# A change to a kernel

A Trainium2 kernel in raw Bass. Each change is traced through the code before it is run; then its result is given, and at the end why.

## The inputs

The reference program's inputs, by name, type and shape:

~~~text
L0_attn_x: float32 [4, 1024, 128]
L0_attn_Wq: float32 [128, 128]
L0_attn_bq: float32 [128]
L0_attn_Wk: float32 [128, 128]
L0_attn_bk: float32 [128]
L0_attn_Wv: float32 [64, 128]
L0_attn_bv: float32 [64]
L0_attn_Wqv: float32 [512, 128]
L0_attn_bqv: float32 [512]
L0_attn_Ws: float32 [1, 40]
L0_attn_bs: float32 [1]
L0_attn_Wf: float32 [128, 128]
L0_attn_bf: float32 [128]
L0_attn_Wr1: float32 [256, 128]
L0_attn_br1: float32 [256]
L0_attn_Wr2: float32 [128, 256]
L0_attn_br2: float32 [128]
L0_attn_g1: float32 [128]
L0_attn_b1: float32 [128]
L0_attn_g2: float32 [128]
L0_attn_b2: float32 [128]
L0_ffn_W1: float32 [512, 128]
L0_ffn_b1: float32 [512]
L0_ffn_W2: float32 [128, 512]
L0_ffn_b2: float32 [128]
~~~

## The kernel

This version passes the check below. Parts that the changes do not touch are left out, as marked.

~~~python
import numpy as np
import concourse.bass as bass
from concourse import mybir
from contextlib import ExitStack
FP32 = mybir.dt.float32
BF16 = mybir.dt.bfloat16
ALU = mybir.AluOpType
ACT = mybir.ActivationFunctionType
AX = mybir.AxisListType
ds = bass.ds
BATCH, SEQ, DIM = 4, 1024, 128
HEADS, HD, R, QK = 16, 8, 8, 32
HIDDEN, FF = 2 * DIM, 4 * DIM
P = 128
TB = SEQ // P
TILES = BATCH * TB
U = BATCH * HEADS
SLOTS = 4
GROUPS = U // SLOTS
GPB = HEADS // SLOTS
VW = R * HD
# ... lines 22 to 38 left out
def spread(ap, n):
    return ap.unsqueeze(2).to_broadcast([ap.shape[0], ap.shape[1], n])
def again(ap, n):
    return ap.unsqueeze(1).to_broadcast([ap.shape[0], n, ap.shape[1]])
class Resident:
    def __init__(self, nc, ctx):
        def sb(name, shape, dtype=FP32):
            return ctx.enter_context(nc.sbuf_tensor(name, shape, dtype))
# ... lines 47 to 49 left out
        self.qs = sb("qs_all", [P, TILES, HEADS])
# ... lines 51 to 66 left out
    def load(self, sp, u, b, slot):
        sp.dma_start(self.k_op[slot][0:PROD_ROWS, :], self.k_parts[ds(u, 1)].rearrange("u c d s -> u (c d) s")
                     .to_broadcast([PARTS, PARTS * HD, SEQ])).then_inc(self.operands_in[slot], DMA)
        for m in range(PARTS):
            sp.dma_start(self.q_op[slot][m * PARTS * HD:(m + 1) * PARTS * HD, :],
                         self.q_parts[m, ds(u, 1)].to_broadcast([PARTS, HD, SEQ])).then_inc(self.operands_in[slot], DMA)
        sp.dma_start(self.v_op[slot][:, :, :], self.v[:, ds(b * TB, TB), :]).then_inc(self.operands_in[slot], DMA)
class Projections:
    def __init__(self, nc, ctx, res, name, ring, turned, qk, v):
        def sb(what, shape, dtype=FP32):
            return [ctx.enter_context(nc.sbuf_tensor(f"{name}_{what}{r}", shape, dtype)) for r in range(ring)]
        self.banks = len(turned)
        def sem(what):
            return ctx.enter_context(nc.semaphore(f"{name}_{what}"))
        self.nc, self.res, self.ring = nc, res, ring
# ... lines 82 to 85 left out
        self.shift = sb("shift", [P, 2, PAIR])
# ... lines 87 to 96 left out
        self.part_ready = [sem(f"part{c}_ready") for c in range(PARTS)]
        self.rest_ready, self.biased = sem("rest_ready"), sem("biased")
        self.stored = sem("stored")
        self.stood = sem("stood")
# ... lines 101 to 108 left out
    def stats(self, dve, n, tile, which):
        src = (self.res.x, self.res.y)[which]
        if which == 1:
            dve.wait_ge(self.y_ready, n + 1).then_inc(self.stood, 1)
        for c in range(PAIR):
            last = self.nc.vector.bn_stats(self.stats_buf[self.at(n)][:, which, c, :],
                                           src[:, ds(tile + c, 1), :].rearrange("p t d -> p (t d)"))
        last.then_inc(self.stats_done, 1)
    def moments(self, dve, n, which):
        dve.wait_ge(self.stats_done, 2 * n + which + 1).then_inc(self.stood, 1)
# ... lines 119 to 123 left out
        for c in range(PAIR):
            mean, var = m[:, which, c, 0:1], m[:, which, c, 1:2]
            self.nc.vector.tensor_scalar(mean, mean, -1.0, None, ALU.mult)
            last = self.nc.vector.tensor_scalar(var, var, EPS, None, ALU.add)
        last.then_inc(self.var_ready, 1)
    def normalize(self, act, n, tile, which):
        res, a = self.res, self.at(n)
        if which == 1:
            self.wait_left(act, self.z_turned, n)
        act.wait_ge(self.rstd_ready, 2 * n + which + 1).then_inc(self.stood, 1)
        for c in range(PAIR):
            src = (res.x, res.y)[which][:, ds(tile + c, 1), :].rearrange("p t d -> p (t d)")
            dst = (res.y[:, ds(tile + c, 1), :].rearrange("p t d -> p (t d)") if which == 0
                   else self.z[a][:, c, :])
            last = self.nc.scalar.activation(dst, src, ACT.Identity, bias=self.shift[a][:, which, c:c + 1],
                                             scale=self.rstd[a][:, which, c:c + 1])
        last.then_inc((self.y_ready, self.z_ready)[which], 1)
    def take_values(self, dve, n, tile):
        dve.wait_ge(self.v_done, n + 1)
        tiles = self.v_bank[self.bank_at(n)][:, 0:PAIR_COLS].rearrange("p (c w) -> p c w", w=P)
        self.nc.vector.tensor_tensor(self.res.v[:, ds(tile, PAIR), :], tiles[:, :, 0:VW],
                                     again(self.res.rows[:, R_BV:R_BV + VW], PAIR), ALU.add)
        self.nc.vector.tensor_tensor(self.res.qs[:, ds(tile, PAIR), :], tiles[:, :, VW:VW + HEADS],
                                     again(self.res.qs_bias[:, :], PAIR), ALU.add).then_inc(self.v_ready, 1)
    def rest(self, engine, n, c):
# ... lines 149 to 152 left out
        engine.tensor_tensor(dst, self.full[a][:, :, :], self.parts[a][:, 2 - c, :, :], ALU.subtract).then_inc(done, 1)
    def rstd_of(self, pool, n, which):
        pool.wait_ge(self.var_ready, 2 * n + which + 1)
        a, done = self.at(n), 2 * n + which + 1
        m, rstd, shift = self.moment[a], self.rstd[a][:, which, :], self.shift[a][:, which, :]
# ... lines 158 to 160 left out
        pool.tensor_tensor(shift, m[:, which, :, 0], rstd, ALU.mult).then_inc(self.rstd_ready, 1)
    def add_biases(self, pool, n, tile):
        res = self.res
        pool.wait_ge(self.z_ready, n + 1).then_inc(self.stood, 1)
        for all_, row in ((res.y, R_BF), (res.x, R_BR2)):
            t = all_[:, ds(tile, PAIR), :]
            pool.tensor_tensor(t, t, again(res.rows[:, row:row + DIM], PAIR), ALU.add).then_inc(self.biased, 1)
# ... lines 168 to 204 left out
    def part(self, act, n, c):
# ... lines 206 to 212 left out
    def store(self, queue, n, pair, q, k, stored):
        queue.wait_ge(self.part_ready[2], n + 1)
        heads, cols = ds(pair // (TB // PAIR) * HEADS, HEADS), ds(pair % (TB // PAIR) * PAIR_COLS, PAIR_COLS)
# ... lines 216 to 220 left out
            queue.dma_start(self.res.k_parts[heads, c, :, cols], parts[:, c, 1, :]).then_inc(stored, DMA)
class Mixing:
    def __init__(self, nc, ctx, res):
        def sb(name, shape, dtype=FP32):
            return ctx.enter_context(nc.sbuf_tensor(name, shape, dtype))
        def sem(name):
            return ctx.enter_context(nc.semaphore(name))
        self.nc, self.res = nc, res
        self.mix_in = sb("mix_in", [P, 2, TB, SLOTS, VW])
        self.product = sb("product", [P, TB * SLOTS, R, HD])
        self.den = sb("den", [P, TB, SLOTS])
        self.rden = sb("rden", [P, TB, SLOTS])
        self.logit = sb("logit", [P, TB * SLOTS, R])
        self.top = sb("top", [P, TB * SLOTS])
        self.total = sb("total", [P, TB * SLOTS])
        self.turn_bank = None
        self.mix_in_ready, self.den_turned = sem("mix_in_ready"), sem("den_turned")
        self.den_ready, self.rden_ready = sem("den_ready"), sem("rden_ready")
        self.logit_product, self.logit_sum, self.logit_scaled, self.logit_ready = (
            sem("logit_product"), sem("logit_sum"), sem("logit_scaled"), sem("logit_ready"))
        self.top_ready, self.logit_shifted, self.mix_exp = sem("top_ready"), sem("logit_shifted"), sem("mix_exp")
        self.total_ready, self.rtotal_ready, self.norm_ready, self.weight_ready = (
            sem("total_ready"), sem("rtotal_ready"), sem("norm_ready"), sem("weight_ready"))
        self.mixed, self.att_done = sem("mixed"), sem("att_done")
        self.stood = sem("stood_pool")
    def step(self, dve, G, b, g, what, first=0, end=TB):
        part = slice(first * SLOTS, end * SLOTS)
        flat = lambda x: x[:, :, :].rearrange("p e s -> p (e s)")
        if what == "denominators":
            dve.wait_ge(self.den_turned, G + 1)
            sums = self.turn_bank[:, :].rearrange("p (e k s) -> p e s k", k=2, s=32)[:, :, 0:SLOTS, :]
            self.nc.vector.tensor_reduce(self.den[:, :, :], sums, AX.X, ALU.add).then_inc(self.den_ready, 1)
            dve.wait_ge(self.den_ready, G + 1)
            self.nc.vector.reciprocal(flat(self.rden), flat(self.den)).then_inc(self.rden_ready, 1)
        elif what == "logit sums":
# ... lines 256 to 280 stand in the diff
                                         ALU.add).then_inc(self.total_ready, 1)
        elif what == "normalizers":
            dve.wait_ge(self.total_ready, G + 1)
            self.nc.vector.reciprocal(self.total[:, :], self.total[:, :]).then_inc(self.rtotal_ready, 1)
# ... lines 285 to 294 stand in the diff
                self.res.att[:, ds(b * TB + first, end - first), ds(g * SLOTS * HD, SLOTS * HD)]
                .rearrange("p e (s d) -> p e s d", d=HD),
# ... lines 297 to 302 stand in the diff
        pool.wait_ge(self.mix_in_ready, SLOTS * G + SLOTS)
        pool.wait_ge(self.att_done, G + 1).then_inc(self.stood, 1)
        pool.tensor_tensor(
            self.product[:, :, :, :].rearrange("p m r d -> p (m r) d"), self.values_of(G),
            again(self.res.rows[:, R_WS + QK:R_WS + QK + HD], TB * SLOTS * R),
            ALU.mult).then_inc(self.logit_product, 1)
    def mix(self, pool, G):
        pool.wait_ge(self.weight_ready, G + 1).then_inc(self.stood, 1)
        pool.tensor_tensor(
            self.product[:, :, :, :].rearrange("p m r d -> p (m r) d"), self.values_of(G),
            spread(self.logit[:, :, :].rearrange("p m r -> p (m r)"), HD),
            ALU.mult).then_inc(self.mixed, 1)
    def exps(self, act, G):
        act.wait_ge(self.logit_shifted, G + 1)
        self.nc.scalar.activation(self.logit[:, :, :], self.logit[:, :, :], ACT.Exp).then_inc(self.mix_exp, 1)
class FeedForwardWeights:
    def __init__(self, nc, ctx, res):
        def sb(name, shape, dtype=FP32):
            return ctx.enter_context(nc.sbuf_tensor(name, shape, dtype))
        def sem(name):
            return ctx.enter_context(nc.semaphore(name))
        self.nc, self.res = nc, res
        self.wr1_n, self.wr2_n = sb("wr1_n", [P, HIDDEN // P, DIM]), sb("wr2_n", [P, HIDDEN])
        self.w1_n, self.w2_n = sb("w1_n", [P, FF // P, DIM]), sb("w2_n", [P, FF])
        self.wr1T, self.wr2T = sb("wr1T", [P, HIDDEN]), sb("wr2T", [P, HIDDEN])
        self.w1T, self.w2T = sb("w1T", [P, FF]), sb("w2T", [P, FF])
        self.ones = sb("ff_ones", [P, P])
        self.absum = sb("absum", [P, 2])
        self.scale = sb("scale", [P, 2, 2])
        self.above, self.below = sb("above", [P, FF]), sb("below", [P, FF])
        self.loaded, self.turned, self.copied = sem("ff_loaded"), sem("ff_turned"), sem("ff_copied")
        self.absum_ready, self.absum_total = sem("absum_ready"), sem("absum_total")
        self.scale_ready, self.tern_step = sem("scale_ready"), sem("tern_step")
    def load(self, sp, a):
        for dst, src in ((self.w1_n[:, :, :], a["W1"].rearrange("(k p) d -> p k d", p=P)),
# ... lines 338 to 366 left out
    def sum_rows(self, dve):
        dve.wait_ge(self.copied, 2)
        for n, w in enumerate((self.w1T, self.w2T)):
            self.nc.vector.tensor_reduce(self.absum[:, n:n + 1], w[:, :], AX.X, ALU.add,
# ... lines 371 to 375 left out
    def scales(self, dve, bank):
        dve.wait_ge(self.absum_total, 1)
        v, scale = self.nc.vector, self.scale
        v.tensor_scalar(scale[:, :, 0], bank[1][:, 0:2], 1.0 / (FF * DIM), 1e-8, ALU.mult,
                        ALU.max).then_inc(self.scale_ready, 1)
        dve.wait_ge(self.scale_ready, 1)
        v.tensor_scalar(scale[:, :, 1], scale[:, :, 0], -0.5, None, ALU.mult).then_inc(self.scale_ready, 1)
        dve.wait_ge(self.scale_ready, 2)
        v.tensor_scalar(scale[:, :, 0], scale[:, :, 0], 0.5, None, ALU.mult).then_inc(self.scale_ready, 1)
    def ternary(self, dve, n):
# ... lines 386 to 393 left out
        v.tensor_tensor(above, above, below, ALU.subtract).then_inc(done, 1)
        dve.wait_ge(done, 5 * n + 3)
        v.tensor_tensor(above, above, w, ALU.subtract).then_inc(done, 1)
        dve.wait_ge(done, 5 * n + 4)
        v.tensor_tensor(w, w, above, ALU.add).then_inc(done, 1)
def block_tiles(r, j):
    return r[:, ds(j * BLOCK_TILES, BLOCK_TILES), :]
def block_tile(r, j, c):
    return r[:, ds(j * BLOCK_TILES + c, 1), :].rearrange("p t d -> p (t d)")
# ... lines 403 to 408 left out
class BlockNorm:
    def __init__(self, nc, ctx, res, name, src):
        def sb(what, shape):
            return ctx.enter_context(nc.sbuf_tensor(f"{name}_{what}", shape, FP32))
        def sem(what):
            return ctx.enter_context(nc.semaphore(f"{name}_{what}"))
        self.nc, self.res, self.src = nc, res, src
# ... lines 416 to 421 left out
        self.stood = sem("stood")
    def moments(self, dve, j):
# ... lines 424 to 427 left out
        dve.wait_ge(self.stats_ready, j + 1).then_inc(self.stood, 1)
# ... lines 429 to 432 left out
        v.tensor_scalar(self.moment[:, :, 1], self.moment[:, :, 1], EPS, None, ALU.add).then_inc(self.var_ready, 1)
# ... lines 434 to 437 left out
    def normalize(self, dve, j):
# ... lines 439 to 441 left out
        for c in range(BLOCK_TILES):
            last = self.nc.vector.tensor_scalar(self.normed[:, c, :], block_tile(self.src, j, c),
                                                self.moment[:, c, 0:1], self.rstd[:, c:c + 1],
                                                ALU.subtract, ALU.mult)
# ... lines 446 to 449 left out
class AttentionOutput:
    def __init__(self, nc, ctx, res, mix):
        def sem(name):
            return ctx.enter_context(nc.semaphore(name))
        self.nc, self.res, self.mix = nc, res, mix
# ... lines 455 to 458 left out
        self.projected, self.x2_ready, self.stood = sem("projected"), sem("x2_ready"), sem("ff_stood")
    def copy(self, act, j):
        if not isinstance(j, int) or j > 0:
            act.wait_ge(self.turned, j).then_inc(self.stood, 1)
        if not isinstance(j, int):
            act.wait_ge(self.mix.att_done, GROUPS + (j + SEQ // HALF) // BLOCKS).then_inc(self.stood, 1)
# ... lines 465 to 477 left out
    def add(self, dve, j, bank):
        dve.wait_ge(self.projected, j + 1)
        y = block_tiles(self.res.y, j)
        self.nc.vector.tensor_tensor(y, split(bank), y, ALU.add).then_inc(self.x2_ready, 1)
        dve.wait_ge(self.x2_ready, j + 1).then_inc(self.stood, 1)
        self.norm.moments(dve, j)
def prepare(nc, res, a):
    ctx = ExitStack()
    with ctx:
        def sb(name, shape, dtype=FP32):
            return ctx.enter_context(nc.sbuf_tensor(name, shape, dtype))
        def sem(name):
            return ctx.enter_context(nc.semaphore(name))
# ... lines 491 to 498 left out
        bank = [ctx.enter_context(nc.psum_tensor(f"prep{n}", [P, HALF], FP32)) for n in range(8)]
        project = Projections(nc, ctx, res, "first", PAIRS_BEFORE, turned=bank[0:2], qk=bank[2:4], v=bank[4:6])
# ... lines 501 to 516 left out
        weights = [(wq_n[:, :], a["Wq"]), (wk_n[:, :], a["Wk"]), (wv_n[:, :], a["Wv"]),
                   (wqv_n[:, :, :], a["Wqv"].rearrange("(k p) d -> p k d", p=P))]
        for at, name, n in ((C_BQ, "bq", 1), (C_BK, "bk", 1), (C_G1, "g1", 1), (C_B1, "b1", 1),
                            (C_G2, "g2", 1), (C_B2, "b2", 1), (C_BR1, "br1", HIDDEN // P),
                            (C_FB1, "fb1", FF // P), (C_BQV, "bqv", QK * HEADS // P)):
            weights.append((cols_n[at:at + n, :], a[name].rearrange("(n p) -> n p", p=P)))
        for n in range(P // QK):
            weights.append((ws_col[n * QK:(n + 1) * QK, :], a["Ws"][0, 0:QK].rearrange("(p n) -> p n", n=1)))
# ... lines 525 to 530 left out
        def _(sp):
# ... lines 532 to 537 left out
            for dst, src in weights[0::2]:
# ... lines 539 to 581 left out
        def _(act):
            for dst, src in weights[1::2]:
# ... lines 584 to 593 left out
            for n in range(PAIRS_BEFORE + 1):
                if n + 1 < PAIRS_BEFORE:
                    project.take_turned(act, n + 1)
                if n < PAIRS_BEFORE:
                    for m in range(2):
                        project.take_qk(act, n, m)
                    project.part(act, n, 0)
                if n > 0:
                    project.part(act, n - 1, 1)
# ... lines 603 to 606 left out
        def _(pe):
            pe.wait_ge(ident_ready, 4)
            pe.wait_ge(weights_in, DMA * len(weights))
# ... lines 610 to 638 left out
        def _(dve):
            dve.memset(ones[:, :], 1.0)
            dve.memset(res.proj[:, VW + HEADS:P], 0.0).then_inc(proj_ready, 1)
            def moments(n, which):
# ... lines 643 to 655 left out
                part = moment[:, cuts[n]:cuts[n + 1], 1]
                nc.vector.tensor_scalar(part, part, EPS, None, ALU.add).then_inc(var_ready, 1)
            def normalize(n, which):
                dve.wait_ge(rstd_ready, 2 * which + n + 1)
                for t in range(cuts[n], cuts[n + 1]):
                    dst = res.y[:, t, :] if which == 0 else project.z[t // PAIR][:, t % PAIR, :]
                    last = nc.vector.tensor_scalar(dst, (res.x, res.y)[which][:, t, :], moment[:, t, 0:1],
                                                   rstd[:, t:t + 1], ALU.subtract, ALU.mult)
# ... lines 664 to 673 left out
            dve.wait_ge(weights_in, DMA * len(weights))
            dve.wait_ge(ident_ready, 4)
            nc.vector.tensor_scalar(sel[:, :], sel[:, :], ws_col[:, 0:1], None, ALU.mult).then_inc(sel_ready, 1)
# ... lines 677 to 679 left out
            for k in range(QK * HEADS // P):
                last = nc.vector.tensor_scalar(sel_b[:, k * SLOTS:(k + 1) * SLOTS], sel[:, :],
                                               res.colsT[:, C_BQV + k:C_BQV + k + 1], None, ALU.mult)
            last.then_inc(selb_ready, 1)
            dve.wait_ge(ws_summed, 1)
            nc.vector.tensor_scalar(res.proj[:, VW:VW + HEADS], bank[5][:, 0:HEADS], QK ** -0.5, None,
                                    ALU.mult).then_inc(proj_ready, 1)
# ... lines 687 to 689 left out
            nc.vector.tensor_scalar(res.qs_bias[:, :], bank[7][:, 128:128 + HEADS], QK ** -0.5,
                                    res.rows[:, R_BS:R_BS + 1], ALU.mult, ALU.add).then_inc(qsb_ready, 1)
# ... lines 692 to 697 left out
def attention(nc, res, mix, joined, ffw, a):
    ctx = ExitStack()
    with ctx:
        def sb(name, shape, dtype=FP32):
            return ctx.enter_context(nc.sbuf_tensor(name, shape, dtype))
        def pb(name, shape):
            return ctx.enter_context(nc.psum_tensor(name, shape, FP32))
        def sem(name):
            return ctx.enter_context(nc.semaphore(name))
# ... lines 707 to 732 left out
        mix_in, mix_in_ready, att_done = mix.mix_in, mix.mix_in_ready, mix.att_done
        mix.turn_bank = turn_bank
# ... lines 735 to 737 left out
        def _(sp):
# ... lines 739 to 742 left out
            def group(G, first, last, along):
                for s in range(SLOTS):
                    u = G * SLOTS + s
                    if s == 1 and not first and not last:
                        sp.wait_ge(project.stored, STORES * DMA * (G if along else PAIRS_ALONG))
                        sp.wait_ge(project.v_ready, G if along else PAIRS_ALONG)
                    if not (last and s >= 1):
                        if not (first and s == 0):
                            sp.wait_ge(pv_done, TB * u)
                        nxt = G if s < 1 else G + 1
                        res.load(sp, nxt * SLOTS + (s + 3) % SLOTS, nxt // GPB, (s + 3) % SLOTS)
# ... lines 754 to 768 left out
        def _(pe):
# ... lines 770 to 800 left out
            def denominators(u, slot):
# ... lines 802 to 816 left out
            def turn_den(G):
# ... lines 818 to 821 left out
                last.then_inc(mix.den_turned, 1)
            def group(G, first, last, along):
                for s in range(SLOTS):
                    u = G * SLOTS + s
                    before = not (first and s == 0)
                    ahead = not (last and s >= 2)
                    Gv, sv, sp_ = (G if s < 2 else G + 1), (s + 2) % SLOTS, (s - 1) % SLOTS
                    for t in range(TB):
# ... lines 830 to 836 left out
                        if t > 0:
                            if t == 1 and not (first and s < 2):
                                pe.wait_ge(mix_in_ready, u - 1)
                            values(u, s, t - 1)
                        elif before:
                            values(u - 1, sp_, TB - 1)
                        if t == 2 and not (last and s == SLOTS - 1):
                            if s == 1 and not first:
                                pe.wait_ge(mix.den_ready, G)
# ... lines 846 to 848 left out
                        if t == 6 and before:
                            if s == 1 and not first:
                                pe.wait_ge(denT_ready, G)
                            denominators(u - 1, sp_)
                            turn_out(u - 1, sp_ % 2)
                        if t == 0 and s == 1 and not first:
# ... lines 855 to 896 left out
            denominators(U - 1, SLOTS - 1)
            turn_den(GROUPS - 1)
        @block.scalar
        def _(act):
            def take_out(u, parity):
                act.wait_ge(pv_done, TB * u + TB)
                nc.scalar.activation(outT[parity][:, :], out_bank[parity][:, :], ACT.Copy).then_inc(outT_ready, 1)
            def take_turned(u, G, slot):
                act.wait_ge(out_turned, u + 1)
                nc.scalar.activation(mix_in[:, ds(G % 2, 1), :, slot, :].rearrange("p g e w -> p (g e) w"),
                                     out_bank[slot % 2][:, :].rearrange("p (e w) -> p e w", w=VW),
                                     ACT.Copy).then_inc(mix_in_ready, 1)
            def take_den(G):
                act.wait_ge(den_done, SLOTS * G + SLOTS)
                nc.scalar.activation(denT[:, :], den_bank[:, :], ACT.Copy).then_inc(denT_ready, 1)
            def take_rows(w, parity, slot_before, G_before):
                act.wait_ge(max_turned, w + 1)
                if slot_before is not None:
                    act.wait_ge(max_in[slot_before], DMA * (G_before + 1))
                nc.scalar.activation(max_rows[parity][:, :], turn_bank[0:MAX_PARTS * TB, 0:P],
                                     ACT.Copy).then_inc(max_rows_ready, 1)
            def group(G, first, last, along):
                for s in range(SLOTS):
                    u = G * SLOTS + s
                    before = not (first and s == 0)
                    for t in range(TB):
                        for h in range(2):
                            if h == 0 and before:
                                act.wait_ge(pv_done, TB * u - TB + t + 1)
                                act.wait_ge(pair_done, TB // 2 * u - TB // 2 + t // 2 + 1)
                            act.wait_ge(col_scored, 2 * TB * u + 2 * t + h + 1)
                            nc.scalar.activation(prob[:, t, h * HALF:(h + 1) * HALF], col_bank[h][:, :],
                                                 ACT.Exp).then_inc(exp_done, 1)
                        if t == 2 and not (last and s == SLOTS - 1):
                            sent = s >= 1 or not first
                            take_rows(u + 1, (s + 1) % 2, (s - 1) % SLOTS if sent else None, G if s >= 1 else G - 1)
                        if t == 1 and before:
                            take_out(u - 1, (s - 1) % 2)
                        if t == 7 and before:
                            if s == 1 and not first:
                                act.wait_ge(att_done, G)
# ... lines 938 to 944 stand in the diff
                        if along and (s, t) == (1, 2):
                            project.normalize(act, G, (G + PAIRS_BEFORE) * PAIR, 1)
                        if along and (s, t) == (1, 7):
                            project.take_turned(act, G)
                        if last and (s, t) == (2, 1):
                            ffw.take_ternary(act, row_bank)
                        if last and (s, t) == (2, 6):
                            ffw.take_relu(act, row_bank)
                        if last and (s, t) == (3, 2):
                            joined.copy(act, 0)
                        if last and (s, t) == (3, 4):
                            joined.take(act, 0, row_bank[1])
                        if along and (s, t) == (2, 5):
                            for m in range(2):
                                project.take_qk(act, G, m)
                        if along and (s, t) == (3, 0):
                            project.part(act, G, 0)
                        if along and (s, t) == (3, 4):
                            project.part(act, G, 1)
            take_rows(0, 0, None, 0)
            group(0, True, False, True)
            with act.Fori(1, PAIRS_ALONG) as G:
                group(G, False, False, True)
            with act.Fori(PAIRS_ALONG, GROUPS - 1) as G:
                group(G, False, False, False)
            group(GROUPS - 1, False, True, False)
            take_out(U - 1, 1)
            take_turned(U - 1, GROUPS - 1, SLOTS - 1)
            take_den(GROUPS - 1)
        @block.vector
        def _(dve):
            def row_max(v, parity, t, h):
                dve.wait_ge(row_scored, 2 * TB * v + 2 * t + h + 1)
                nc.vector.tensor_reduce(rowmax[:, parity, t, h:h + 1], row_bank[h][:, :], AX.X,
                                        ALU.max).then_inc(max_done, 1)
            def split_max(w, parity, step):
                reduce = nc.vector.tensor_reduce
                high, low = max_part(parity, 0), max_part(parity, 1)
                if step == 0:
                    dve.wait_ge(max_done, 2 * TB * w + 2 * TB)
                    reduce(high, rowmax[:, parity, :, :], AX.X, ALU.max)
                    reduce(pieces[:, :, 0], rowmax[:, parity, :, :], AX.X, ALU.max).then_inc(high_ready, 1)
                elif step == 1:
                    dve.wait_ge(high_ready, w + 1)
                    reduce(pieces[:, :, 1], high.unsqueeze(2), AX.X, ALU.max, negate=True).then_inc(pieces_ready, 1)
                else:
                    dve.wait_ge(pieces_ready, w + 1)
                    with nc.allow_low_precision(reason="the low part of a maximum is stored in bfloat16"):
                        reduce(low, pieces[:, :, :], AX.X, ALU.add).then_inc(max_split, 1)
            PLAN = {
# ... lines 995 to 1011 stand in the diff
                    u = G * SLOTS + s
                    before = not (first and s == 0)
                    ahead = not (last and s >= 2)
                    for t in range(TB):
                        for h in range(2):
                            if ahead:
                                row_max(u + 2, s % 2, t, h)
                            if 2 * t + h < 3 and not (last and s == SLOTS - 1):
                                split_max(u + 1, (s + 1) % 2, 2 * t + h)
                        if not first:
                            for step in PLAN.get((s, t), ()):
                                mix.step(dve, G - 1, (G - 1) // GPB, (G - 1) % GPB, *step)
                        if last and (s, t) == (2, 2):
                            ffw.sum_rows(dve)
                        if last and (s, t) == (2, 5):
                            ffw.scales(dve, row_bank)
                        if last and (s, t) in ((2, 6), (2, 7)):
                            ffw.ternary(dve, t - 6)
                        if last and (s, t) == (3, 7):
                            joined.add(dve, 0, row_bank[0])
                        if along:
                            tile = (G + PAIRS_BEFORE) * PAIR
                            if (s, t) == (0, 0):
                                project.stats(dve, G, tile, 0)
                            elif (s, t) == (0, 1):
                                project.moments(dve, G, 0)
                            elif (s, t) == (0, 5):
                                project.stats(dve, G, tile, 1)
                            elif (s, t) == (0, 6):
                                project.moments(dve, G, 1)
                            elif (s, t) == (3, 0):
                                project.take_values(dve, G, tile)
            dve.memset(ffw.ones[:, :], 1.0)
            dve.sem_inc(att_done, 1)
            dve.memset(max_parts[:, :, :], 0.0)
            dve.memset(onehot[:, :, :], 0.0).then_inc(onehot_set, 1)
            dve.wait_ge(onehot_set, 1)
            for s in range(SLOTS):
                last = dve.memset(onehot[:, s, s:s + 1], 1.0)
            last.then_inc(onehot_set, 1)
            for v in range(2):
                for t in range(TB):
                    for h in range(2):
                        row_max(v, v, t, h)
                if v == 0:
                    for step in range(3):
                        split_max(0, 0, step)
            group(0, True, False, True)
            with dve.Fori(1, PAIRS_ALONG) as G:
                group(G, False, False, True)
            with dve.Fori(PAIRS_ALONG, GROUPS - 1) as G:
                group(G, False, False, False)
            group(GROUPS - 1, False, True, False)
            joined.norm.normalize(dve, 0)
            mix.step(dve, GROUPS - 1, BATCH - 1, GPB - 1, "denominators")
        @block.gpsimd
        def _(pool):
            def pairs(u, slot, k, known_free):
                pool.wait_ge(exp_done, 2 * TB * u + 4 * k + 4)
                if not known_free:
                    if k % 2 == 0:
                        pool.wait_ge(den_done, u - 1)
                    else:
                        pool.wait_ge(quad_in[k // 2], DMA * u)
                dst = quad[:, slot % 2, k // 2, :] if k % 2 == 0 else addend[:, k // 2, :]
                pool.tensor_tensor(dst, prob[:, 2 * k, :], prob[:, 2 * k + 1, :], ALU.add).then_inc(pair_done, 1)
            def quads(u, slot, k):
                pool.wait_ge(pair_done, TB // 2 * u + 2 * k + 2).then_inc(mix.stood, 1)
                pool.dma_start(quad[:, slot % 2, k, :], addend[:, k, :], accum_op=ALU.add).then_inc(quad_in[k], DMA)
            def group(G, first, along):
                for s in range(SLOTS):
# ... lines 1083 to 1094 stand in the diff
                            project.rstd_of(pool, G, 1)
                        if along and s == 1 and k == 2:
                            project.add_biases(pool, G, (G + PAIRS_BEFORE) * PAIR)
                        if along and s == 3 and k in (0, 2):
                            project.rest(pool, G, k // 2)
            for all_, row in ((res.y, R_BF), (res.x, R_BR2)):
                t = all_[:, 0:PAIR * PAIRS_BEFORE, :]
                pool.tensor_tensor(t, t, again(res.rows[:, row:row + DIM], PAIR * PAIRS_BEFORE), ALU.add)
            group(0, True, True)
            with pool.Fori(1, PAIRS_ALONG) as G:
                group(G, False, True)
            with pool.Fori(PAIRS_ALONG, GROUPS) as G:
                group(G, False, False)
            joined.norm.root(pool, 0)
def feed_forward(nc, res, mix, joined, ffw, out):
    ctx = ExitStack()
    with ctx:
        def sb(name, shape, dtype=FP32):
            return ctx.enter_context(nc.sbuf_tensor(name, shape, dtype))
        def sem(name):
            return ctx.enter_context(nc.semaphore(name))
        T, N = BLOCK_TILES, BLOCKS
        HT, FT = HIDDEN // P, FF // P
        LAG = 3
        G = GROUPS - 1
        norm2, norm3 = joined.norm, BlockNorm(nc, ctx, res, "norm3", res.x)
        onT, hT = sb("onT", [P, HALF]), sb("hT", [P, HT, HALF])
        x3nT, gT = sb("x3nT", [P, HALF]), sb("gT", [P, FT, HALF])
        y_out = sb("y_out", [P, T, DIM])
        psum = lambda name: ctx.enter_context(nc.psum_tensor(name, [P, HALF], FP32))
        turn_bank, turn2_bank = psum("ff_turn_bank"), psum("ff_turn2_bank")
        mid_bank, down_bank = psum("mid_bank"), psum("down_bank")
        wide = [psum(f"wide{n}") for n in range(FT)]
        hidden_done, reduced, up_done, down_done = (sem("hidden_done"), sem("reduced"), sem("up_done"),
                                                    sem("down_done"))
# ... lines 1130 to 1132 left out
        y_ready, y_stored = sem("y_ready"), sem("y_stored")
        stood = sem("fed_stood")
        block = ctx.enter_context(nc.Block())
        def live(j):
            return not isinstance(j, int) or 0 <= j < N
        def steps(engine, step, extra=None):
            for k in range(1, LAG + 1):
                step(k)
                if extra:
                    extra(k)
            with engine.Fori(LAG + 1, N) as k:
                step(k)
            for k in range(N, N + LAG):
                step(k)
        @block.sync
        def _(sp):
            rows = out.rearrange("b (t p) d -> (b t) p d", p=P)
            def step(k):
                if live(k - 3):
                    sp.wait_ge(y_ready, k - 2)
                    sp.dma_start(rows[ds((k - 3) * T, T)].rearrange("t p d -> p t d"),
                                 y_out[:, :, :]).then_inc(y_stored, DMA)
            steps(sp, step)
            sp.wait_ge(y_stored, DMA * N)
        @block.gpsimd
        def _(pool):
            def add_fb2(j):
                pool.wait_ge(norm3.ready, j + 1).then_inc(stood, 1)
                x = block_tiles(res.x, j)
                pool.tensor_tensor(x, x, again(res.rows[:, R_FB2:R_FB2 + DIM], T), ALU.add).then_inc(fb2_added, 1)
            def step(k):
                if live(k - 2):
                    norm3.root(pool, k - 2)
                if live(k):
                    norm2.root(pool, k)
# ... lines 1168 to 1174 stand in the diff
        @block.tensor
        def _(pe):
            def up(j):
                for f in range(FT):
                    if f == 0:
                        pe.wait_ge(x3nT_ready, j + 1)
                    nc.tensor.matmul(wide[f][:, :], ffw.w1T[:, f * P:(f + 1) * P], x3nT[:, :],
                                     start=True, stop=True).then_inc(up_done, 1)
            def down(j):
                pe.wait_ge(gelu_done, FT * j + FT)
                if not isinstance(j, int) or j > 0:
                    pe.wait_ge(y_ready, j)
                for c in range(T):
                    for f in range(FT):
                        last = nc.tensor.matmul(down_bank[:, c * P:(c + 1) * P], gT[:, f, c * P:(c + 1) * P],
                                                ffw.w2T[:, f * P:(f + 1) * P], start=(f == 0), stop=(f == FT - 1))
                last.then_inc(down_done, 1)
            def hidden(j):
                pe.wait_ge(onT_ready, j + 1)
                for f in range(HT):
                    nc.tensor.matmul(wide[f][:, :], ffw.wr1T[:, f * P:(f + 1) * P], onT[:, :],
                                     start=True, stop=True).then_inc(hidden_done, 1)
            def reduce(j):
                pe.wait_ge(hT_ready, HT * j + HT)
                if live(j + 1):
                    pe.wait_ge(joined.x2_ready, j + 2)
                for c in range(T):
                    for f in range(HT):
                        last = nc.tensor.matmul(mid_bank[:, c * P:(c + 1) * P], hT[:, f, c * P:(c + 1) * P],
                                                ffw.wr2T[:, f * P:(f + 1) * P], start=(f == 0), stop=(f == HT - 1))
                last.then_inc(reduced, 1)
            def step(k):
                if live(k - 3):
                    up(k - 3)
                if live(k):
                    if not isinstance(k, int) or k > 2:
                        pe.wait_ge(x3nT_ready, k - 2)
# ... lines 1212 to 1228 left out
        def _(act):
# ... lines 1230 to 1239 left out
            def step(k):
                if live(k):
                    joined.copy(act, k)
                if live(k - 3):
                    gelu(k - 3)
                if live(k):
                    joined.take(act, k, turn_bank)
                if live(k - 1):
                    act.wait_ge(norm2.turned, k)
                    nc.scalar.activation(onT[:, :], turn2_bank[:, :], ACT.Identity,
                                         bias=res.colsT[:, C_B2:C_B2 + 1],
                                         scale=res.colsT[:, C_G2:C_G2 + 1]).then_inc(onT_ready, 1)
                    relu(k - 1)
                if live(k - 2):
                    act.wait_ge(norm3.turned, k - 1)
                    nc.scalar.activation(x3nT[:, :], turn_bank[:, :], ACT.Copy).then_inc(x3nT_ready, 1)
            def extra(k):
                if k == 2:
                    mix.exps(act, G)
            steps(act, step, extra)
        @block.vector
        def _(dve):
            def fed(j):
                dve.wait_ge(reduced, j + 1)
                x, y = block_tiles(res.x, j), block_tiles(res.y, j)
                nc.vector.tensor_tensor(y, split(mid_bank), y, ALU.add).then_inc(x3_part, 1)
                dve.wait_ge(x3_part, j + 1)
                nc.vector.tensor_tensor(x, x, y, ALU.add).then_inc(x3_ready, 1)
                dve.wait_ge(x3_ready, j + 1).then_inc(stood, 1)
                norm3.moments(dve, j)
            def result(j):
                dve.wait_ge(down_done, j + 1)
                dve.wait_ge(fb2_added, j + 1)
                if not isinstance(j, int) or j > 0:
                    dve.wait_ge(y_stored, DMA * j)
# ... lines 1275 to 1284 stand in the diff
                    for what in MIXING.get((k, place), ()):
                        mix.step(dve, G, BATCH - 1, GPB - 1, what)
            def step(k):
                if live(k - 2):
                    fed(k - 2)
                    mixing(k, 3)
                    norm3.normalize(dve, k - 2)
                if live(k):
                    joined.add(dve, k, mid_bank)
                    mixing(k, 2)
                if live(k - 3):
                    result(k - 3)
                if live(k):
                    norm2.normalize(dve, k)
                mixing(k, "end")
            steps(dve, step)
def build(nc, args, out):
    ctx = ExitStack()
    with ctx:
        res = Resident(nc, ctx)
        prepare(nc, res, args)
        mix = Mixing(nc, ctx, res)
        ffw = FeedForwardWeights(nc, ctx, res)
        joined = AttentionOutput(nc, ctx, res, mix)
        attention(nc, res, mix, joined, ffw, args)
        feed_forward(nc, res, mix, joined, ffw, out)
_NAMES = {
    "L0_attn_x": "x", "L0_attn_Wq": "Wq", "L0_attn_bq": "bq", "L0_attn_Wk": "Wk", "L0_attn_bk": "bk",
    "L0_attn_Wv": "Wv", "L0_attn_bv": "bv", "L0_attn_Wqv": "Wqv", "L0_attn_bqv": "bqv", "L0_attn_Ws": "Ws",
    "L0_attn_bs": "bs", "L0_attn_Wf": "Wf", "L0_attn_bf": "bf", "L0_attn_Wr1": "Wr1", "L0_attn_br1": "br1",
    "L0_attn_Wr2": "Wr2", "L0_attn_br2": "br2", "L0_attn_g1": "g1", "L0_attn_b1": "b1", "L0_attn_g2": "g2",
    "L0_attn_b2": "b2", "L0_ffn_W1": "W1", "L0_ffn_b1": "fb1", "L0_ffn_W2": "W2", "L0_ffn_b2": "fb2",
}
def kernel(**inputs):
    import numpy as _np
# ... lines 1320 to 1328 left out
    out = nc.dram_tensor("out", (BATCH, SEQ, DIM), _mybir.dt.float32, kind="ExternalOutput").ap()
# ... lines 1330 to 1332 left out
~~~

## The check

Each version is built for the chip and then run in the instruction-level simulator with its race detector on. The run must end, and the outputs must be finite and agree with the reference within bounds. A version can fail by a data race, a semaphore race, a deadlock, NaN or inf, wrong values, a read of memory that it has not written, or a refusal by the build. The simulator fills memory that was never written with NaN and refuses most reads of bytes that still belong to an earlier tile. The race detector takes semaphore waits and drains, with what follows from them, as order. Queue order serves between TensorE's matmuls and transposes, except in the row-tile case below; on another engine it does not order a compute instruction's write after an earlier compute instruction's read, whatever the distance. It also counts as data races, when nothing orders them, two engines on one PSUM bank and 32-partition quadrant, reads included; two matmuls from different row tiles of one tiling mode into one bank and quadrant; and two Pool instructions in which different Q7 cores both read or both write the same 16 partitions, the cores being counted from each operand's start partition. A wait on an engine's compute instruction covers its earlier compute instructions. Most reads of SBUF or PSUM bytes last written under another tensor's name are refused, padding included.

## Change 1, to the kernel above

~~~diff
--- before.py
+++ after.py
@@ -256,25 +256,9 @@
             dve.wait_ge(self.logit_product, G + 1)
             self.nc.vector.tensor_reduce(self.logit[:, part, :], self.product[:, part, :, :], AX.X,
                                          ALU.add).then_inc(self.logit_sum, end - first)
-        elif what == "logits over denominators":
-            dve.wait_ge(self.logit_sum, TB * G + TB)
-            dve.wait_ge(self.rden_ready, G + 1)
-            self.nc.vector.tensor_tensor(self.logit[:, :, :], self.logit[:, :, :], spread(flat(self.rden), R),
-                                    ALU.mult).then_inc(self.logit_scaled, 1)
-        elif what == "query part":
-            dve.wait_ge(self.logit_scaled, G + 1)
-            self.nc.vector.tensor_tensor(
-                self.logit[:, :, :].rearrange("p (e s) r -> p e s r", s=SLOTS),
-                self.logit[:, :, :].rearrange("p (e s) r -> p e s r", s=SLOTS),
-                self.res.qs[:, ds(b * TB, TB), ds(g * SLOTS, SLOTS)].unsqueeze(3)
-                .to_broadcast([P, TB, SLOTS, R]), ALU.add).then_inc(self.logit_ready, 1)
         elif what == "maxima":
             dve.wait_ge(self.logit_ready, G + 1)
             self.nc.vector.tensor_reduce(self.top[:, :], self.logit[:, :, :], AX.X, ALU.max).then_inc(self.top_ready, 1)
-        elif what == "shift":
-            dve.wait_ge(self.top_ready, G + 1)
-            self.nc.vector.tensor_tensor(self.logit[:, :, :], self.logit[:, :, :], spread(self.top[:, :], R),
-                                    ALU.subtract).then_inc(self.logit_shifted, 1)
         elif what == "totals":
             dve.wait_ge(self.mix_exp, G + 1)
             self.nc.vector.tensor_reduce(self.total[:, :], self.logit[:, :, :], AX.X,
@@ -285,10 +269,6 @@
             dve.wait_ge(self.rtotal_ready, G + 1)
             self.nc.vector.tensor_tensor(self.total[:, :], self.total[:, :], flat(self.rden),
                                          ALU.mult).then_inc(self.norm_ready, 1)
-        elif what == "weights":
-            dve.wait_ge(self.norm_ready, G + 1)
-            self.nc.vector.tensor_tensor(self.logit[:, :, :], self.logit[:, :, :], spread(self.total[:, :], R),
-                                    ALU.mult).then_inc(self.weight_ready, 1)
         elif what == "output":
             dve.wait_ge(self.mixed, G + 1)
             last = self.nc.vector.tensor_reduce(
@@ -297,6 +277,26 @@
                 self.product[:, part, :, :].rearrange("p (e s) r d -> p e s d r", s=SLOTS), AX.X, ALU.add)
             if end == TB:
                 last.then_inc(self.att_done, 1)
+    def logits(self, pool, G, b, g):
+        flat = lambda x: x[:, :, :].rearrange("p e s -> p (e s)")
+        pool.wait_ge(self.logit_sum, TB * G + TB)
+        pool.wait_ge(self.rden_ready, G + 1).then_inc(self.stood, 1)
+        pool.tensor_tensor(self.logit[:, :, :], self.logit[:, :, :], spread(flat(self.rden), R),
+                           ALU.mult).then_inc(self.logit_scaled, 1)
+        pool.wait_ge(self.logit_scaled, G + 1).then_inc(self.stood, 1)
+        pool.tensor_tensor(
+            self.logit[:, :, :].rearrange("p (e s) r -> p e s r", s=SLOTS),
+            self.logit[:, :, :].rearrange("p (e s) r -> p e s r", s=SLOTS),
+            self.res.qs[:, ds(b * TB, TB), ds(g * SLOTS, SLOTS)].unsqueeze(3)
+            .to_broadcast([P, TB, SLOTS, R]), ALU.add).then_inc(self.logit_ready, 1)
+    def shift(self, pool, G):
+        pool.wait_ge(self.top_ready, G + 1).then_inc(self.stood, 1)
+        pool.tensor_tensor(self.logit[:, :, :], self.logit[:, :, :], spread(self.top[:, :], R),
+                           ALU.subtract).then_inc(self.logit_shifted, 1)
+    def weights(self, pool, G):
+        pool.wait_ge(self.norm_ready, G + 1).then_inc(self.stood, 1)
+        pool.tensor_tensor(self.logit[:, :, :], self.logit[:, :, :], spread(self.total[:, :], R),
+                           ALU.mult).then_inc(self.weight_ready, 1)
     def values_of(self, G):
         return self.mix_in[:, ds(G % 2, 1), :, :, :].rearrange("p g e s (r d) -> p (g e s r) d", d=HD)
     def logit_products(self, pool, G):
@@ -938,7 +938,7 @@
                             take_turned(u - 1, G if s > 0 else G - 1, (s - 1) % SLOTS)
                         if t == 7 and s == 0 and not first:
                             take_den(G - 1)
-                        if t == 5 and s == 2 and not first:
+                        if t == 7 and s == 2 and not first:
                             mix.exps(act, G - 1)
                         if along and (s, t) == (0, 4):
                             project.normalize(act, G, (G + PAIRS_BEFORE) * PAIR, 0)
@@ -995,17 +995,13 @@
                 (1, 1): [("denominators",)],
                 (1, 4): [("logit sums", 0, 1)],
                 (1, 5): [("logit sums", 1, 2)],
-                (1, 6): [("logit sums", 2, 5)],
-                (1, 7): [("logit sums", 5, 8)],
-                (2, 2): [("logits over denominators",), ("query part",)],
+                (1, 6): [("logit sums", 2, 6)],
+                (1, 7): [("logit sums", 6, 8)],
                 (2, 3): [("maxima",)],
-                (2, 4): [("shift",)],
-                (2, 6): [("totals",), ("normalizers",)],
-                (3, 0): [("weights",)],
-                (3, 4): [("output", 0, 1)],
-                (3, 5): [("output", 1, 3)],
-                (3, 6): [("output", 3, 5)],
-                (3, 7): [("output", 5, 8)],
+                (3, 0): [("totals",), ("normalizers",)],
+                (3, 5): [("output", 0, 2)],
+                (3, 6): [("output", 2, 6)],
+                (3, 7): [("output", 6, 8)],
             }
             def group(G, first, last, along):
                 for s in range(SLOTS):
@@ -1083,12 +1079,17 @@
                     u = G * SLOTS + s
                     if s == 1 and not first:
                         mix.logit_products(pool, G - 1)
+                    if s == 2 and not first:
+                        mix.logits(pool, G - 1, (G - 1) // GPB, (G - 1) % GPB)
                     if s == 3 and not first:
+                        mix.weights(pool, G - 1)
                         mix.mix(pool, G - 1)
                     for k in range(TB // 2):
                         pairs(u, s, k, first and (s == 0 or (s == 1 and k % 2 == 0)))
                         if k % 2 == 1:
                             quads(u, s, k // 2)
+                        if k == 1 and s == 2 and not first:
+                            mix.shift(pool, G - 1)
                         if along and s == 0 and k == 0:
                             project.rstd_of(pool, G, 0)
                         if along and s == 0 and k == 2:
@@ -1168,7 +1169,12 @@
                 if live(k - 2):
                     add_fb2(k - 2)
             def extra(k):
+                if k == 1:
+                    mix.logits(pool, G, BATCH - 1, GPB - 1)
+                if k == 2:
+                    mix.shift(pool, G)
                 if k == 3:
+                    mix.weights(pool, G)
                     mix.mix(pool, G)
             mix.logit_products(pool, G)
             steps(pool, step, extra)
@@ -1275,10 +1281,8 @@
                 nc.vector.tensor_tensor(y_out[:, :, :], split(down_bank), block_tiles(res.x, j),
                                         ALU.add).then_inc(y_ready, 1)
             MIXING = {(1, "end"): ["logit sums"],
-                      (2, 3): ["logits over denominators", "query part"],
-                      (2, 2): ["maxima", "shift"],
+                      (2, 2): ["maxima"],
                       (3, 3): ["totals", "normalizers"],
-                      (3, 2): ["weights"],
                       (3, "end"): ["output"]}
             def mixing(k, place):
                 if isinstance(k, int):
~~~

### Trace

1. Inventory.
 - `step` loses four branches: "logits over denominators", "query part", "shift" and "weights".
 - `Mixing` gains the Pool methods `logits`, `shift` and `weights`. They touch `logit`, `rden`, `top`, `total` and `res.qs`, plus `logit_scaled`, `logit_ready`, `logit_shifted`, `weight_ready` and `stood`.
 - ScalarE `exps` moves from (2,5) to (2,7).
 - `PLAN` drops the moved steps, puts totals and normalizers at (3,0), and recuts the sums and outputs.
 - The Pool `group` calls `logits` at the start of s=2, `shift` after k=1 of s=2, and `weights` before `mix` at s=3.
 - The feed-forward Pool `extra` calls them at k=1, 2 and 3, and `MIXING` loses the moved entries.

2. Names and operands. Does a method hide an attribute? `Mixing` sets `logit`, `logit_sum` and `weight_ready`, but nothing called `logits`, `shift` or `weights`. All operands are SBUF fp32, so the PSUM ban on GpSimd is not touched. Flat `rden` is [128,32] and `spread(...,R)` makes it [128,32,8], equal to `logit`. `top` and `total` are [128,32] and spread alike. The query part is [128,8,4,8] on each side, with a zero-step last dim for `res.qs`: three free dims. The Trainium skill gives the tensor_tensor layout three 3-D patterns, and VectorE issued the same operation with these shapes. All operands start at partition 0, so each Q7 core keeps its own 16 partitions.

3. Recut sums. The `logit_sum` increments per group are 1 (0..1), 1 (1..2), 4 (2..6) and 2 (6..8), total 8. Pool waits `TB * G + TB`: for its argument 0 that is 8, for argument 7 it is 64, and for 15 it is 128 after the whole-range sum in feed-forward. The outputs cover 0..2, 2..6 and 6..8, and only the last has `end == TB`, so `att_done` still rises once per group.

4. Inputs of `logits`. In loop group G the argument is G-1. Pool waits `logit_sum` 8G and `rden_ready` G, both VectorE increments, so the sums and the reciprocal are complete. Who wrote `res.qs`? `prepare` did for the early tiles, in an earlier block, and `take_values` at (3,0) for tile `(G + PAIRS_BEFORE) * PAIR`. The read for group G-1 comes after VectorE's (1,7) sum of group G, and that wait covers every earlier `take_values`. VectorE itself used to read `qs` at (2,2), between the same two `take_values`, so the data is the same. The constants for pairs are left out. A simultaneous write by `take_values` is possible only for the pair of group G, which the old read at (2,2) also preceded in value; the question is whether the bytes overlap. Were they to overlap, the old read would have returned unfilled tiles, because `qs` has a tile per row and each is filled once. So they are disjoint.

5. Chain on `logit`, argument g.
 - The scale increments `logit_scaled`, and the query part waits g+1 before reading it. The Q7 skew that the Trainium skill warns of in the GPSIMD dispatch section is covered by that wait.
 - VectorE maxima waits `logit_ready` g+1 and increments `top_ready`.
 - Pool `shift` waits `top_ready`, so the maxima read is finished before the write.
 - `exps` waits `logit_shifted`.
 - Totals waits `mix_exp`, then come `total_ready`, `rtotal_ready` and `norm_ready`.
 - `weights` waits `norm_ready`, which covers the totals read and, through it, the ScalarE write.
 - `mix` waits `weight_ready`.
 Each handoff has a wait.

6. Reuse in the next group. VectorE's first sum overwrites `logit` after `logit_product`. On Pool that instruction stands behind the previous `mix` and `weights`, so their reads are covered. Next `rden` is written at (1,1): VectorE's previous output waited `mixed`, a Pool instruction behind both `logits` and `weights`, so that write is ordered. `top` is rewritten after the next `logit_ready`, behind the old `shift`. `total` is rewritten after the next `mix_exp`, which follows the next `logit_shifted`, behind the old `weights`.

7. `product`. `mix` formerly waited for a VectorE `weight_ready`, which proved that the logit sums had read `product`. Now that increment is Pool's own. Does the proof survive? `weights` waits `norm_ready`, incremented by VectorE after those sums, and `mix` stands behind that wait. It also covers the overwrite of Pool's own earlier product, which the sums had waited for.

8. Hang test, loop group G, s=2. Pool stops before pairs(u,2) until VectorE (1,7). That needs PE scores at s=1, which need ScalarE s=1, which needs `pair_done` of s=0 only; Pool has issued s=1 as well. PE may go on to s=2, since ScalarE's s=2 waits name pairs of s=1. `shift` comes after k=1 (exp_done through t=3) and waits for VectorE (2,3), which needs `logit_ready`, already issued by Pool. ScalarE waits at (2,7) only after its own t=7 exponentials, so pairs k=0 and 1 are not blocked. No circle.

9. s=3. Pool finishes s=2 pairs, which need exponentials through (2,7), issued ahead of `exps`. Then `weights` waits for VectorE (3,0), whose totals need `exps`, and whose row maxima need PE at s=3, t=0. ScalarE at s=3 wants pairs of s=2, already issued. VectorE (3,5) waits `mixed`; `mix` needs nothing later than (3,0). ScalarE `part` 1 at (3,4) lies with Pool `rest` at k=0, after `mix`; `mix` does not wait for that part. The PE project lines are left out, but no printed new wait points at them. Group 0 skips every new call by `not first`; in the last group the ternary work of VectorE at (2,6) and (2,7) precedes (3,0), and its printed steps wait on its own counters.

10. Feed-forward.
 - k=1: Pool does `norm2.root(1)`, then `logits`. VectorE normalizes block 1, then does the sums at the end, so the root is ahead of the blocking wait. Final `rden` was made at the end of attention.
 - k=2: Pool does `norm3.root(0)`, `norm2.root(2)`, `add_fb2(0)` and `shift`. VectorE runs `fed(0)`, `norm3.normalize(0)`, `joined.add(2)` and maxima, all served by earlier Pool entries. ScalarE calls `exps` after its step 2.
 - k=3: VectorE `fed(1)` needs relu(1) of ScalarE step 2, issued before `exps`. Totals needs `mix_exp`. Pool `norm3.root(1)`, `norm2.root(3)` and `add_fb2(1)` wait for VectorE work that depends on no `weights`. Then come `weights`, `mix`, and output at "end".
 No circle here either, and `att_done` reaches 17 as before.

11. Semaphore ownership. Each of the four moved counters has one incrementing engine, and each increment is by one and chained to the next. `mix.stood` is incremented on Pool only, and no printed wait uses it. The arithmetic is the same fp32 operations in the same order.

12. Weighing. No fault was found. The riskiest new access is Pool's in-place write of `logit` in `shift` and `weights`, between VectorE reads and the ScalarE write. `pool.wait_ge(self.top_ready, G + 1)` and `pool.wait_ge(self.norm_ready, G + 1)` close it. What doubt remains lies in left-out PE and projection waits. The forecast is a pass.

Verdict before the run: it passes the check (chance of passing: 89 in 100).

### Result

The version passed the check. It also gave the right result on a Trainium2 chip.

## Why change 1 passed

A near version deadlocked:

~~~text
DeadlockException: Deadlock detected!
simulate(): machine quiescent with 18 timeline(s) still parked — deadlock:
  Core 0: DVE waits for PL, PL waits for DVE.
  The program has branches, so an instruction said to be still to come may never run.
  Core 0: DVE is stuck at I-7463 (EventSemaphore, just before kernel.py:443): norm2_rstd_ready (Sem181) is 1 and must be >= 2. PL I-6950
~~~

From that version to this one:

~~~diff
--- before.py
+++ after.py
@@ -1170,4 +1170,6 @@
                     add_fb2(k - 2)
             def extra(k):
+                if k == 1:
+                    mix.logits(pool, G, BATCH - 1, GPB - 1)
                 if k == 2:
                     mix.shift(pool, G)
@@ -1176,5 +1178,4 @@
                     mix.mix(pool, G)
             mix.logit_products(pool, G)
-            mix.logits(pool, G, BATCH - 1, GPB - 1)
             steps(pool, step, extra)
         @block.tensor
~~~

The easiest place to break is Pool's blocking wait in the feed-forward block. `logits` starts with `pool.wait_ge(self.logit_sum, TB * G + TB)`. VectorE raises the last of that count in the sums that `MIXING` puts at `(1, "end")`, after `norm2.normalize(dve, k)` for k=1. That normalize needs the second `norm2` root, which Pool issues inside `step(1)` by `norm2.root(pool, k)`. The passing version calls `mix.logits` in `extra(k)` under `if k == 1:`, and `steps` runs `step(k)` before `extra(k)`, so the root is issued first.

The near version calls `mix.logits` before `steps(pool, step, extra)`. Pool then waits for sums that VectorE reaches only after a root that stands behind Pool's wait. The message shows VectorE's end: `norm2_rstd_ready` is 1 and must be at least 2. The 1 comes from `joined.norm.root(pool, 0)` in the attention block. Pool's end is cut off in the printed message; its wait in `logits` is likely the other half.

The rule comes from the code: an in-order engine must issue what its partner needs before it blocks on that partner. The data handoffs hold through `logit_scaled`, `logit_ready`, `top_ready`, `logit_shifted`, `norm_ready` and `weight_ready`. The wait between the two Pool writes also meets the Trainium skill's GPSIMD dispatch warning.

The trace in hindsight. The forecast was right. Step 10 decided it: at k=1 "the root is ahead of the blocking wait", which is the line the near version loses.
Step 4 is false where it says "A simultaneous write by `take_values` is possible only for the pair of group G": none is possible, because maxima at (2,3) waits `logit_ready`, incremented by Pool's `qs` read, before VectorE reaches `take_values` at (3,0). Its argument about disjoint tiles was not needed.
Steps 8 and 9 rested partly on left-out PE and projection lines; the pass settles their doubt about a hang in the simulator, and the chip run gave the right result.

To carry over. When work with a blocking wait moves to another in-order engine, list what the producer of that wait needs from the same engine, and check that each such instruction is issued before the wait, in the prologue and first loop steps as well.
